# A change to a kernel

A Trainium2 kernel in Tile. Each change is traced through the code before it is run; then its result is given, and at the end why.

## The inputs

The reference program's inputs, by name, type and shape:

~~~text
L0_attn_x: float32 [4, 1024, 256]
L0_attn_wq: float32 [256, 256]
L0_attn_w_down: float32 [256, 128]
L0_attn_wk_up: float32 [128, 256]
L0_attn_wv_up: float32 [128, 256]
L0_attn_wo: float32 [256, 256]
L0_ffn_q_nw: float32 [255, 256]
L0_ffn_q_nb: float32 [255]
L0_ffn_q_w1: float32 [256, 256, 16]
L0_ffn_q_b1: float32 [256, 16]
L0_ffn_q_w2: float32 [256, 16, 256]
L0_ffn_q_b2: float32 [256, 256]
L0_ffn_k_nw: float32 [255, 256]
L0_ffn_k_nb: float32 [255]
L0_ffn_k_w1: float32 [256, 256, 16]
L0_ffn_k_b1: float32 [256, 16]
L0_ffn_k_w2: float32 [256, 16, 256]
L0_ffn_k_b2: float32 [256, 256]
L0_ffn_v_nw: float32 [255, 256]
L0_ffn_v_nb: float32 [255]
L0_ffn_v_w1: float32 [256, 256, 16]
L0_ffn_v_b1: float32 [256, 16]
L0_ffn_v_w2: float32 [256, 16, 256]
L0_ffn_v_b2: float32 [256, 256]
L0_ffn_f_nw: float32 [255, 256]
L0_ffn_f_nb: float32 [255]
L0_ffn_f_w1: float32 [256, 256, 16]
L0_ffn_f_b1: float32 [256, 16]
L0_ffn_f_w2: float32 [256, 16, 256]
L0_ffn_f_b2: float32 [256, 256]
~~~

## The kernel

This version passes the check below.

~~~python
import math
from contextlib import ExitStack
import numpy as np
import concourse.bacc as bacc
import concourse.bass as bass
import concourse.tile as tile
from concourse import mybir
from concourse._compat import with_exitstack
from concourse.bass_utils import run_bass_kernel_spmd
from concourse.bass_types import dram_disjoint_views
from concourse.masks import make_identity, make_upper_triangular
F32 = mybir.dt.float32
BF16 = mybir.dt.bfloat16
I32 = mybir.dt.int32
AF = mybir.ActivationFunctionType
ALU = mybir.AluOpType
AX = mybir.AxisListType
PSUM = bass.MemoryType.PSUM
DRAM = bass.MemoryType.DRAM
P = 128
B, T, E = 4, 1024, 256
NTOK = B * T
NT = NTOK // P
TPB = T // P
KC = E // P
DEPTH = 8
NODES = 2**DEPTH - 1
LEAVES = 2**DEPTH
LW = 16
EPB = P // LW
NBLK = LEAVES // EPB
BLK_LEVEL = 5
NGRP = (NTOK - NBLK) // P + NBLK
GCOL = 64
NSLOT = NGRP * P
FFFS = ("q", "k", "v", "f")
XW = E + len(FFFS)
WROW = E + KC * P + 1
H = 16
HD = E // H
HPAD = 32
LAT = E // 2
PAGE = 64
NEG = -1.0e30
C_JC, C_G, C_B, C_N2, C_EID, C_PID = 0, 32, 96, 128, 256, 257
C_COLS = 258
def bc(ap, axis, n):
    v = ap.unsqueeze(axis)
    shape = list(v.shape)
    shape[axis] = n
    return v.to_broadcast(shape)
@with_exitstack
def macaron_kernel(ctx: ExitStack, tc: tile.TileContext, a: dict, out: bass.AP):
    nc = tc.nc
    const = ctx.enter_context(tc.tile_pool(name="const", bufs=1))
    resid = ctx.enter_context(tc.tile_pool(name="resid", bufs=1))
    dram = ctx.enter_context(tc.tile_pool(name="dram", bufs=1, space=DRAM))
    pbig = ctx.enter_context(tc.tile_pool(name="pbig", bufs=3, space=PSUM))
    psm = ctx.enter_context(tc.tile_pool(name="psm", bufs=2, space=PSUM))
    n_big = [0]
    def big(shape):
        n_big[0] += 1
        return pbig.tile(shape, F32, tag="big", name=f"big{n_big[0]}")
    def sm(shape):
        n_big[0] += 1
        return psm.tile(shape, F32, tag="sm", name=f"sm{n_big[0]}")
    xres = resid.tile([P, NT, E], F32, name="xres")
    xn = None
    ident = const.tile([P, P], F32, name="ident")
    make_identity(nc, ident)
    tri = const.tile([P, P], BF16, name="tri")
    make_upper_triangular(nc, tri, 1.0, diag=False)
    ones = const.tile([P, P], BF16, name="ones")
    nc.gpsimd.memset(ones, 1.0)
    cst = const.tile([P, C_COLS], F32, name="cst")
    nc.sync.dma_start(cst, a["cst"])
    blk_i = const.tile([P, NBLK], BF16, name="blk_i")
    nc.vector.tensor_copy(blk_i, cst[:, C_B : C_B + NBLK])
    node2 = const.tile([P, P], BF16, name="node2")
    nc.vector.tensor_copy(node2, cst[:, C_N2 : C_N2 + P])
    nwT = const.tile([P, KC, len(FFFS), NODES], F32, name="nwT")
    negnb = const.tile([P, len(FFFS), NODES], F32, name="negnb")
    with tc.tile_pool(name="nodes", bufs=2) as np_:
        nb = np_.tile([P, len(FFFS), NODES], F32, name="nb", bufs=1)
        for f, nm in enumerate(FFFS):
            nc.scalar.dma_start(nb[:, f, :], a[f"{nm}_nb"].partition_broadcast(P))
            pt = sm([P, KC, 2 * P])
            for r in range(2):
                n = min(P, NODES - r * P)
                nw = np_.tile([P, E], F32, name="nw")
                nc.sync.dma_start(nw[:n], a[f"{nm}_nw"][r * P : r * P + n, :])
                for c in range(KC):
                    nc.tensor.transpose(
                        pt[:, c, r * P : r * P + n], nw[:n, c * P : (c + 1) * P], ident[:n, :n]
                    )
            nc.vector.tensor_copy(nwT[:, :, f, :], pt[:, :, :NODES])
        nc.vector.tensor_scalar_mul(negnb, nb, -1.0)
    wcat = [dram.tile([NBLK * P, WROW], F32, name=f"wcat_{nm}") for nm in FFFS]
    xs, osrt = [], []
    for nm in FFFS[:3]:
        xs.append(dram.tile([NSLOT, XW], F32, name=f"xs_{nm}"))
        osrt.append(dram.tile([NSLOT, E], F32, name=f"os_{nm}"))
    xs.append(xs[0])
    osrt.append(osrt[0])
    zero = const.tile([P, XW], F32, name="zero")
    nc.vector.memset(zero, 0.0)
    for i in range(3):
        nc.scalar.dma_start(xs[i].rearrange("(g p) c -> p g c", p=P), bc(zero, 1, NGRP))
    def pack_weights(f, wp):
        nm = FFFS[f]
        nc.scalar.dma_start(wcat[f][:, :E], a[f"{nm}_w2"].rearrange("n l d -> (n l) d"))
        b1 = wp.tile([NBLK, P], F32, name=f"b1_{nm}", tag="b1")
        nc.sync.dma_start(b1, a[f"{nm}_b1"].rearrange("(b e) l -> b (e l)", e=EPB))
        pb = sm([P, NBLK])
        nc.tensor.transpose(pb, b1, ident[:NBLK, :NBLK])
        nb_half = P // EPB
        for hf in range(LEAVES // P):
            w1 = wp.tile([P, E, LW], F32, name=f"w1_{nm}{hf}", tag="w1")
            nc.sync.dma_start(w1, a[f"{nm}_w1"][hf * P : (hf + 1) * P])
            wt = wp.tile([P, nb_half, KC * P + 1], F32, name=f"wt_{nm}{hf}", tag="wt")
            nc.scalar.copy(
                wt[:, :, KC * P], pb[:, hf * nb_half : (hf + 1) * nb_half]
            )
            for c in range(KC):
                dst = wt[:, :, c * P : (c + 1) * P].rearrange("p b (e l) -> p l b e", l=LW)
                for l0 in range(0, LW, 4):
                    pw = sm([P, 4, P])
                    for l in range(4):
                        nc.tensor.transpose(pw[:, l, :], w1[:, c * P : (c + 1) * P, l0 + l], ident)
                    nc.scalar.copy(
                        dst[:, l0 : l0 + 4], pw.rearrange("p l (b e) -> p l b e", e=EPB)
                    )
            r0 = hf * nb_half * P
            nc.sync.dma_start(
                wcat[f][r0 : r0 + nb_half * P, E:].rearrange("(b p) c -> p b c", p=P), wt
            )
    def mean_var(pool, src, n, nm):
        mv = pool.tile([P, n, 2], F32, name=nm, tag=nm)
        for i in range(n):
            st = pool.tile([P, 6], F32, name=f"{nm}_st", tag="bn_st")
            nc.vector.bn_stats(st, src[:, i, :])
            nc.vector.bn_aggr(mv[:, i, :], st)
        return mv
    def layernorm(pool, dst, src, n):
        mv = mean_var(pool, src, n, "ln_mv")
        r = pool.tile([P, n], F32, name="ln_r", tag="ln_r")
        nc.vector.tensor_scalar_add(r, mv[:, :, 1], 1e-5)
        nc.scalar.activation(r, r, AF.Sqrt)
        nc.vector.reciprocal(r, r)
        for i in range(n):
            nc.vector.tensor_scalar(
                dst[:, i, :], src[:, i, :], mv[:, i, 0:1], r[:, i : i + 1], ALU.subtract, ALU.mult
            )
    def sd_norm(pool, dst, n):
        mv = mean_var(pool, dst, n, "sd_mv")
        r = pool.tile([P, n], F32, name="sd_r", tag="sd_r")
        nc.scalar.activation(r, mv[:, :, 1], AF.Sqrt, scale=E / (E - 1.0))
        nc.vector.tensor_scalar_add(r, r, 1e-5)
        nc.scalar.activation(r, r, AF.Sqrt)
        nc.vector.reciprocal(r, r)
        for i in range(n):
            nc.vector.tensor_scalar(
                dst[:, i, :], dst[:, i, :], mv[:, i, 0:1], r[:, i : i + 1], ALU.subtract, ALU.mult
            )
    def transposed(pool, src, nm, bufs=None):
        pt = sm([P, KC, P])
        for c in range(KC):
            nc.tensor.transpose(pt[:, c, :], src[:, c * P : (c + 1) * P], ident)
        dst = pool.tile([P, KC, P], F32, name=nm, tag=nm, bufs=bufs)
        nc.scalar.copy(dst, pt)
        return dst
    TB = 4
    def decide(pool, bits, i, t, f0, nf):
        xT = transposed(pool, xn[:, t, :], "xT")
        pl = big([P, 2, 512])
        for half in range((nf + 1) // 2):
            f, n = f0 + 2 * half, min(2, nf - 2 * half)
            for c in range(KC):
                nc.tensor.matmul(
                    pl[:, half, : n * NODES],
                    xT[:, c, :],
                    nwT[:, c, f : f + n, :],
                    start=(c == 0),
                    stop=(c == KC - 1),
                )
            nc.vector.tensor_tensor(
                bits[:, i, 2 * half : 2 * half + n, :],
                pl[:, half, : n * NODES].rearrange("p (f n) -> p f n", n=NODES),
                negnb[:, f : f + n, :],
                ALU.is_gt,
            )
    def follow(pool, bits, t, f0, nf, oh, leaf):
        n = TB * nf
        bt = bits.rearrange("p t f n -> p (t f) n")
        heap = pool.tile([P, n, 2 * P], BF16, name="heap", tag="heap")
        nc.vector.tensor_copy(heap[:, :, 3], bt[:, :, 0])
        nc.vector.tensor_scalar(heap[:, :, 2], bt[:, :, 0], -1.0, 1.0, ALU.mult, ALU.add)
        for d in range(1, DEPTH - 1):
            w = 2**d
            child = heap[:, :, 2 * w : 4 * w].rearrange("p n (w s) -> p n w s", s=2)
            par = heap[:, :, w : 2 * w]
            nc.vector.tensor_tensor(child[:, :, :, 1], par, bt[:, :, w - 1 : 2 * w - 1], ALU.mult)
            nc.vector.tensor_tensor(child[:, :, :, 0], par, child[:, :, :, 1], ALU.subtract)
        last = pool.tile([P, n, P], BF16, name="last", tag="last")
        nc.vector.tensor_tensor(last, bt[:, :, P - 1 : 2 * P - 1], bc(node2, 1, n), ALU.add)
        nc.vector.tensor_tensor(last, last, heap[:, :, P : 2 * P], ALU.mult)
        lf = pool.tile([P, n], F32, name="lf", tag="lf")
        nc.vector.tensor_reduce(lf, last, AX.X, ALU.add)
        hot = heap[:, :, NBLK : 2 * NBLK]
        nc.vector.tensor_copy(
            oh[:, t : t + TB].rearrange("p t f b -> p (t f) b"), hot
        )
        num = pool.tile([P, n, NBLK], BF16, name="num", tag="num")
        nc.vector.tensor_tensor(num, hot, bc(blk_i, 1, n), ALU.mult)
        blk = pool.tile([P, n], F32, name="blk", tag="blk")
        nc.vector.tensor_reduce(blk, num, AX.X, ALU.add)
        nc.vector.tensor_copy(leaf[:, t : t + TB, :], lf.rearrange("p (t f) -> p t f", f=nf))
        nc.vector.scalar_tensor_tensor(
            xn[:, t : t + TB, E + f0 : E + f0 + nf],
            blk.rearrange("p (t f) -> p t f", f=nf),
            -float(EPB),
            lf.rearrange("p (t f) -> p t f", f=nf),
            ALU.mult,
            ALU.add,
        )
    def place(pool, nf, oh, slot, gidx):
        acc = pool.tile([P, NT + 1, nf, NBLK], BF16, name="acc")
        nc.vector.memset(acc[:, 0], 0.0)
        for t in range(NT):
            nc.vector.tensor_tensor(acc[:, t + 1], acc[:, t], oh[:, t], ALU.add)
        pc = sm([P, nf, NBLK])
        nc.tensor.matmul(pc, ones, acc[:, NT], start=True, stop=True)
        cnt = pool.tile([P, nf, NBLK], F32, name="cnt")
        nc.vector.tensor_copy(cnt, pc)
        for f in range(nf):
            m1 = pool.tile([P, NBLK, NT], BF16, name="m1", tag="m1")
            nc.vector.tensor_tensor(
                m1, bc(cnt[:, f, :], 2, NT), bc(cst[:, C_JC : C_JC + NT], 1, NBLK), ALU.is_gt
            )
            ng = pool.tile([P, NBLK], F32, name="ng", tag="ng")
            nc.vector.tensor_reduce(ng, m1, AX.X, ALU.add)
            gend = pool.tile([P, NBLK], F32, name="gend", tag="gend")
            onesf = cst[:, C_B + 1 : C_B + 2].to_broadcast([P, NBLK])
            nc.vector.tensor_tensor_scan(gend, onesf, ng, 0.0, ALU.mult, ALU.add)
            first = pool.tile([P, NBLK], F32, name="first", tag="first")
            nc.vector.tensor_sub(first, gend, ng)
            nc.vector.tensor_scalar_mul(first, first, float(P))
            m2 = pool.tile([P, GCOL, NBLK], BF16, name="m2", tag="m2")
            nc.vector.tensor_tensor(
                m2, bc(cst[:, C_G : C_G + GCOL], 2, NBLK), bc(gend, 1, GCOL), ALU.is_ge
            )
            gb = pool.tile([P, GCOL], F32, name="gb", tag="gb")
            nc.vector.tensor_reduce(gb, m2, AX.X, ALU.add)
            nc.vector.tensor_scalar(gb, gb, float(NBLK - 1), float(P), ALU.min, ALU.mult)
            nc.vector.tensor_scalar(
                gidx[:, f, :], gb, cst[:, C_PID : C_PID + 1], None, ALU.add
            )
            pr = big([P, 2, NT // 2, NBLK])
            for h in range(2):
                ts_ = slice(h * NT // 2, (h + 1) * NT // 2)
                nc.tensor.matmul(pr[:, h], tri, oh[:, ts_, f, :], start=True, stop=False)
                nc.tensor.matmul(pr[:, h], ones, acc[:, ts_, f, :], start=False, stop=True)
            row = pool.tile([P, NT, NBLK], F32, name="row", tag="row")
            nc.vector.tensor_tensor(
                row, pr.rearrange("p h t b -> p (h t) b"), bc(first, 1, NT), ALU.add
            )
            nc.vector.tensor_tensor(row, row, oh[:, :, f, :], ALU.mult)
            sf = pool.tile([P, NT], F32, name="sf", tag="sf")
            nc.vector.tensor_reduce(sf, row, AX.X, ALU.add)
            nc.vector.tensor_copy(slot[:, f, :], sf)
    def scatter(fs, slot):
        views = {f: dram_disjoint_views(xs[f], NT) for f in fs}
        for t in range(NT):
            for i, f in enumerate(fs):
                nc.gpsimd.indirect_dma_start(
                    out=views[f][t],
                    out_offset=bass.IndirectOffsetOnAxis(ap=slot[:, i, t : t + 1], axis=0),
                    in_=xn[:, t, :],
                    in_offset=None,
                )
    def leaves(pool, f, gidx, func):
        def load(g):
            xg = pool.tile([P, XW], F32, name="xg", tag="xg", bufs=4)
            nc.sync.dma_start(xg, xs[f][g * P : (g + 1) * P, :])
            wg = pool.tile([P, WROW], F32, name="wg", tag="wg", bufs=6)
            nc.gpsimd.indirect_dma_start(
                out=wg,
                out_offset=None,
                in_=wcat[f],
                in_offset=bass.IndirectOffsetOnAxis(ap=gidx[:, g : g + 1], axis=0),
            )
            pa = big([P, 2, 4, P])
            for c in range(KC):
                nc.tensor.transpose(pa[:, 0, c, :], xg[:, c * P : (c + 1) * P], ident)
            nc.tensor.transpose(
                pa[:, 0, KC, :], xg[:, E + f : E + f + 1].to_broadcast([P, P]), ident
            )
            xT = pool.tile([P, KC + 1, P], F32, name="xgT", tag="xgT", bufs=3)
            nc.vector.tensor_copy(xT, pa[:, 0, : KC + 1, :])
            return wg, pa, xT
        def hidden(wg, pa, xT):
            ph = pa[:, 1, 0, :]
            for c in range(KC):
                nc.tensor.matmul(
                    ph,
                    wg[:, E + c * P : E + (c + 1) * P],
                    xT[:, c, :],
                    start=(c == 0),
                    stop=(c == KC - 1),
                )
            hid = pool.tile([P, P], F32, name="hid", tag="hid", bufs=3)
            nc.scalar.activation(hid, ph, func, bias=wg[:, WROW - 1 : WROW])
            nc.vector.scalar_tensor_tensor(
                hid, xT[:, KC, :], cst[:, C_EID : C_EID + 1], hid, ALU.is_equal, ALU.mult
            )
            return wg, hid
        def result(g, wg, hid):
            po = sm([P, E])
            nc.tensor.matmul(po, hid, wg[:, :E], start=True, stop=True)
            og = pool.tile([P, E], F32, name="og", tag="og", bufs=4)
            nc.scalar.copy(og, po)
            nc.sync.dma_start(osrt[f][g * P : (g + 1) * P, :], og)
        loaded, hid = {}, {}
        for g in range(NGRP + 2):
            if g < NGRP:
                loaded[g] = load(g)
            if 0 <= g - 1 < NGRP:
                hid[g - 1] = hidden(*loaded.pop(g - 1))
            if g >= 2:
                result(g - 2, *hid.pop(g - 2))
    def fetch(pool, f, i, t, slot, leaf, nm, bufs=3):
        y = pool.tile([P, E], F32, name=f"y_{nm}", tag=f"y_{nm}", bufs=bufs)
        nc.gpsimd.indirect_dma_start(
            out=y,
            out_offset=None,
            in_=osrt[f],
            in_offset=bass.IndirectOffsetOnAxis(ap=slot[:, i, t : t + 1], axis=0),
        )
        b2 = pool.tile([P, E], F32, name=f"b2_{nm}", tag=f"b2_{nm}", bufs=bufs)
        nc.gpsimd.indirect_dma_start(
            out=b2,
            out_offset=None,
            in_=a[f"{FFFS[f]}_b2"],
            in_offset=bass.IndirectOffsetOnAxis(ap=leaf[:, t, i : i + 1], axis=0),
        )
        return y, b2
    def score(pool, qT, kT, i):
        ps = big([P, T])
        for n0 in range(0, T, 512):
            for c in range(KC):
                nc.tensor.matmul(
                    ps[:, n0 : n0 + 512],
                    qT[:, c, i * P : (i + 1) * P],
                    kT[:, c, n0 : n0 + 512],
                    start=(c == 0),
                    stop=(c == KC - 1),
                )
        mx = pool.tile([P, 1], F32, name="mx", tag="mx")
        nc.vector.tensor_reduce(mx, ps, AX.X, ALU.max)
        nc.vector.tensor_scalar_mul(mx, mx, -1.0 / math.sqrt(E))
        pr = pool.tile([P, T], F32, name="pr", tag="pr")
        rs = pool.tile([P, 1], F32, name="rs", tag="rs")
        nc.scalar.activation(pr, ps, AF.Exp, bias=mx, scale=1.0 / math.sqrt(E), accum_out=rs)
        nc.vector.reciprocal(rs, rs)
        return pr, rs
    def weigh(pool, vb, t, pr, rs):
        pt = big([P, TPB, P])
        for j in range(TPB):
            nc.tensor.transpose(pt[:, j, :], pr[:, j * P : (j + 1) * P], ident)
        pT = pool.tile([P, TPB, P], F32, name="pT", tag="pT")
        hb = TPB // 2
        nc.vector.tensor_copy(pT[:, :hb], pt[:, :hb])
        nc.scalar.copy(pT[:, hb:], pt[:, hb:])
        po = sm([P, E])
        for j in range(TPB):
            nc.tensor.matmul(po, pT[:, j, :], vb[:, j, :], start=(j == 0), stop=(j == TPB - 1))
        nc.vector.scalar_tensor_tensor(
            xn[:, t, :E], po, rs, xn[:, t, :E], ALU.mult, ALU.add
        )
    def ffn(first: bool, last: bool):
        nonlocal xn
        fs = (0, 1, 2)
        with ExitStack() as es:
            xnp = es.enter_context(tc.tile_pool(name="xnp", bufs=1))
            xn = xnp.tile([P, NT, XW], F32, name="xn")
            idx = es.enter_context(tc.tile_pool(name="idx", bufs=1))
            slot = idx.tile([P, 3, NT], I32, name="slot")
            leaf = idx.tile([P, NT, 3], I32, name="leaf")
            gidx = idx.tile([P, 3, GCOL], I32, name="gidx")
            slot_f = idx.tile([P, 1, NT], I32, name="slot_f")
            leaf_f = idx.tile([P, NT, 1], I32, name="leaf_f")
            gidx_f = idx.tile([P, 1, GCOL], I32, name="gidx_f")
            oh_f = idx.tile([P, NT, 1, NBLK], BF16, name="oh_f")
            with tc.tile_pool(name="route", bufs=1) as rp:
                oh = rp.tile([P, NT, 3, NBLK], BF16, name="oh")
                with tc.tile_pool(name="head", bufs=2) as hp, ExitStack() as ws:
                    if first:
                        wp = ws.enter_context(tc.tile_pool(name="pack", bufs=2))
                        for f in range(len(FFFS)):
                            pack_weights(f, wp)
                    nc.vector.memset(xn[:, :, E:], 0.0)
                    for t in range(0, NT, TB):
                        if first:
                            for i in range(t, t + TB):
                                nc.sync.dma_start(
                                    xres[:, i, :],
                                    a["x"][i // TPB, (i % TPB) * P : (i % TPB + 1) * P, :],
                                )
                        layernorm(hp, xn[:, t : t + TB, :E], xres[:, t : t + TB, :], TB)
                        sd_norm(hp, xn[:, t : t + TB, :E], TB)
                        bits = hp.tile([P, TB, 3, NODES], BF16, name="bits", tag="bits")
                        for i in range(TB):
                            decide(hp, bits, i, t + i, 0, 3)
                        follow(hp, bits, t, 0, 3, oh, leaf)
                place(rp, 3, oh, slot, gidx)
            scatter(fs, slot)
            with tc.tile_pool(name="leaves", bufs=2) as lp:
                for f in fs:
                    leaves(lp, f, gidx[:, f, :], AF.Relu)
            with tc.tile_pool(name="attn", bufs=2) as ap:
                for b in range(B):
                    qT = ap.tile([P, KC, T], F32, name="qT", tag="qT")
                    kT = ap.tile([P, KC, T], F32, name="kT", tag="kT")
                    vb = ap.tile([P, TPB, E], F32, name="vb", tag="vb")
                    for i in range(TPB):
                        t = b * TPB + i
                        for f, dst in ((0, qT), (1, kT)):
                            y, b2 = fetch(ap, f, f, t, slot, leaf, FFFS[f])
                            nc.vector.tensor_add(y, y, b2)
                            pt = sm([P, KC, P])
                            for c in range(KC):
                                nc.tensor.transpose(pt[:, c, :], y[:, c * P : (c + 1) * P], ident)
                            nc.scalar.copy(dst[:, :, i * P : (i + 1) * P], pt)
                        y, b2 = fetch(ap, 2, 2, t, slot, leaf, "v")
                        nc.vector.tensor_add(vb[:, i, :], y, b2)
                    pr = None
                    for i in range(TPB + 1):
                        ahead = score(ap, qT, kT, i) if i < TPB else None
                        if pr:
                            weigh(ap, vb, b * TPB + i - 1, *pr)
                            if (i - 1) % TB == 0:
                                bits = ap.tile([P, TB, 1, NODES], BF16, name="bits_f", tag="bits_f")
                            decide(ap, bits, (i - 1) % TB, b * TPB + i - 1, 3, 1)
                            if i % TB == 0:
                                follow(ap, bits, b * TPB + i - TB, 3, 1, oh_f, leaf_f)
                        pr = ahead
            with tc.tile_pool(name="route_f", bufs=1) as rp:
                place(rp, 1, oh_f, slot_f, gidx_f)
            scatter((3,), slot_f)
            with tc.tile_pool(name="leaves_f", bufs=2) as lp:
                leaves(lp, 3, gidx_f[:, 0, :], AF.Gelu)
            with tc.tile_pool(name="end", bufs=2) as ep:
                for t in range(NT):
                    y, b2 = fetch(ep, 3, 0, t, slot_f, leaf_f, "f", bufs=4)
                    nc.vector.tensor_add(y, y, b2)
                    nc.vector.tensor_add(y, y, xn[:, t, :E])
                    nc.vector.scalar_tensor_tensor(
                        xres[:, t, :], y, 0.5, xres[:, t, :], ALU.mult, ALU.add
                    )
                    if last:
                        nc.sync.dma_start(
                            out[t // TPB, (t % TPB) * P : (t % TPB + 1) * P, :], xres[:, t, :]
                        )
    def attention():
        QB = 4
        QN = QB * P
        MROW, PROW = HD, HD + 1
        with ExitStack() as es:
            wp = es.enter_context(tc.tile_pool(name="aw", bufs=1))
            ap = es.enter_context(tc.tile_pool(name="mla", bufs=2))
            wq = wp.tile([P, KC, E], F32, name="wq_sb")
            nc.sync.dma_start(wq, a["wq"].rearrange("(c p) n -> p c n", p=P))
            wd = wp.tile([P, KC, LAT], F32, name="wd_sb")
            nc.sync.dma_start(wd, a["w_down"].rearrange("(c p) n -> p c n", p=P))
            wkv = wp.tile([P, 2, E], F32, name="wkv_sb")
            nc.sync.dma_start(wkv[:, 0, :], a["wk_up"])
            nc.sync.dma_start(wkv[:, 1, :], a["wv_up"])
            wo = wp.tile([P, KC, E], F32, name="wo_sb")
            nc.sync.dma_start(wo, a["wo"].rearrange("(c p) n -> p c n", p=P))
            rope = wp.tile([P, TPB, 2, HD], F32, name="rope_sb")
            nc.sync.dma_start(rope, a["rope"])
            kpad = wp.tile([P, H, HPAD], F32, name="kpad")
            qpad = wp.tile([P, H, HPAD], F32, name="qpad")
            mpad = wp.tile([P, H, HPAD], F32, name="mpad")
            for pad in (kpad, qpad, mpad):
                nc.vector.memset(pad, 0.0)
            nc.vector.memset(kpad[:, :, MROW : MROW + 1], 1.0)
            qhide = wp.tile([P, TPB, TPB], F32, name="qhide")
            khide = wp.tile([P, TPB, TPB], F32, name="khide")
            for hide in (qhide, khide):
                nc.vector.memset(hide, 0.0)
            for i in range(TPB):
                nc.vector.memset(qhide[:PAGE, i, i : i + 1], NEG)
                nc.vector.memset(khide[PAGE:, i, i : i + 1], 1.0)
            vpads = []
            for n in range(2):
                v = wp.tile([P, TPB, H, HPAD], F32, name=f"vpad{n}")
                nc.gpsimd.memset(v, 0.0)
                nc.gpsimd.memset(v[:, :, :, HD : HD + 1], 1.0)
                vpads.append(v)
            def rotate(dst, src, i):
                s2 = src.rearrange("p h (w s) -> p h w s", s=2)
                tmp = ap.tile([P, H, HD], F32, name="rtmp", tag="rtmp")
                t2 = tmp.rearrange("p h (w s) -> p h w s", s=2)
                sn = rope[:, i, 1, :].rearrange("p (w s) -> p w s", s=2)
                nc.vector.tensor_tensor(dst[:, :, :HD], src, bc(rope[:, i, 0, :], 1, H), ALU.mult)
                for s in range(2):
                    nc.vector.tensor_tensor(
                        t2[:, :, :, s], s2[:, :, :, 1 - s], bc(sn[:, :, s], 1, H), ALU.mult
                    )
                nc.gpsimd.tensor_add(dst[:, :, :HD], dst[:, :, :HD], tmp)
                hide = qhide if dst is qpad else khide
                nc.gpsimd.tensor_copy(dst[:, :, PROW : PROW + TPB], bc(hide[:, i, :], 1, H))
            def heads_out(src):
                pt = sm([P, H // 4, P])
                for hg in range(H // 4):
                    nc.tensor.transpose(
                        pt[:, hg, :],
                        src[:, 4 * hg : 4 * hg + 4, :].rearrange("p h d -> p (h d)"),
                        ident,
                    )
                return pt
            mv = wp.tile([P, NT, 2], F32, name="mv")
            for t in range(NT):
                st = ap.tile([P, 6], F32, name="bn_st", tag="bn_st")
                nc.vector.bn_stats(st, xres[:, t, :])
                nc.vector.bn_aggr(mv[:, t, :], st)
            rstd = wp.tile([P, NT], F32, name="rstd")
            nc.vector.tensor_scalar_add(rstd, mv[:, :, 1], 1e-5)
            nc.scalar.activation(rstd, rstd, AF.Sqrt)
            nc.vector.reciprocal(rstd, rstd)
            qTs, kTs = {}, {}
            def prepare(b, i):
                v, t = vpads[b % 2], b * TPB + i
                if i == 0:
                    qTs[b] = ap.tile([P, H // 4, T], F32, name="qTh", tag="qTh")
                    kTs[b] = ap.tile([P, H // 4, T], F32, name="kTh", tag="kTh")
                z = ap.tile([P, E], F32, name="z", tag="z")
                nc.vector.tensor_scalar(
                    z, xres[:, t, :], mv[:, t, 0:1], rstd[:, t : t + 1], ALU.subtract, ALU.mult
                )
                zT = transposed(ap, z, "zT")
                yield
                pl = sm([LAT, P])
                for c in range(KC):
                    nc.tensor.matmul(
                        pl, wd[:, c, :], zT[:, c, :], start=(c == 0), stop=(c == KC - 1)
                    )
                lat = ap.tile([LAT, P], F32, name="lat", tag="lat")
                nc.scalar.copy(lat, pl)
                yield
                pq = sm([P, H, HD])
                for c in range(KC):
                    nc.tensor.matmul(
                        pq, zT[:, c, :], wq[:, c, :], start=(c == 0), stop=(c == KC - 1)
                    )
                rotate(qpad, pq, i)
                yield
                pk = sm([P, 2, H, HD])
                nc.tensor.matmul(pk, lat, wkv, start=True, stop=True)
                rotate(kpad, pk[:, 0], i)
                nc.scalar.copy(v[:, i, :, :HD], pk[:, 1])
                yield
                nc.scalar.copy(qTs[b][:, :, i * P : (i + 1) * P], heads_out(qpad))
                yield
                nc.scalar.copy(kTs[b][:, :, i * P : (i + 1) * P], heads_out(kpad))
            mxs = {}
            def largest(b, i, hg, c):
                qT, kT, w = qTs[b], kTs[b], (i + 1) * P
                if (b, i) not in mxs:
                    mxs[b, i] = ap.tile([P, 2, H], F32, name="mxh", tag="mxh")
                n0 = 512 * c
                n = min(512, w - n0)
                ps = [big([P, 2, 512]) for _ in range(2)]
                for u in range(4):
                    r = HPAD * u
                    nc.tensor.matmul(
                        ps[u // 2][:, u % 2, :n],
                        qT[r : r + HPAD, hg, i * P : (i + 1) * P],
                        kT[r : r + HPAD, hg, n0 : n0 + n],
                        start=True,
                        stop=True,
                    )
                for k in range(2):
                    h = 4 * hg + 2 * k
                    nc.vector.tensor_reduce(
                        mxs[b, i][:, c, h : h + 2], ps[k][:, :, :n], AX.X, ALU.max
                    )
                return 4 * n / 960.0 + 0.3
            def guard(b, i):
                mx = mxs.pop((b, i))
                if i >= QB:
                    nc.vector.tensor_max(mx[:, 0], mx[:, 0], mx[:, 1])
                nc.gpsimd.tensor_scalar_mul(mpad[:, :, MROW], mx[:, 0], -1.0)
                yield
                q = qTs[b][:, :, i * P : (i + 1) * P]
                nc.vector.tensor_tensor(q, heads_out(mpad), q, ALU.add)
                if i % QB == QB - 1:
                    done.add((b, i // QB))
            def weights(b, qb, hg, j, pTs):
                qT, kT = qTs[b], kTs[b]
                off = max(0, (j - QB * qb) * P)
                ps = [big([P, 2, 512]) for _ in range(2)]
                for u in range(4):
                    r = HPAD * u
                    nc.tensor.matmul(
                        ps[u // 2][:, u % 2, off:],
                        kT[r : r + HPAD, hg, j * P : (j + 1) * P],
                        qT[r : r + HPAD, hg, qb * QN + off : (qb + 1) * QN],
                        start=True,
                        stop=True,
                    )
                for pair in range(2):
                    pT = ap.tile([P, 2, QN], F32, name="pTh", tag="pTh", bufs=6)
                    nc.scalar.activation(
                        pT[:, :, off:], ps[pair][:, :, off:], AF.Exp, scale=1.0 / math.sqrt(HD)
                    )
                    pTs[j, pair] = pT
            def weigh(b, qb, hg, j, pTs, acc):
                off = max(0, (j - QB * qb) * P)
                for pair in range(2):
                    pT = pTs.pop((j, pair))
                    for u in range(2):
                        r = HPAD * (2 * pair + u)
                        nc.tensor.matmul(
                            acc[r : r + HPAD, off:],
                            vpads[b % 2][:, j, 4 * hg + 2 * pair + u, :],
                            pT[:, u, off:],
                            start=(j == 0),
                            stop=(j == QB * qb + QB - 1),
                        )
            def finish(b, i, ou, n):
                pt = sm([P, H, HPAD])
                for hg in range(H // 4):
                    nc.tensor.transpose(
                        pt[:, 4 * hg : 4 * hg + 4, :].rearrange("p h d -> p (h d)"),
                        ou[:, hg, n * P : (n + 1) * P],
                        ident,
                    )
                rs = ap.tile([P, H], F32, name="rsh", tag="rsh")
                nc.vector.reciprocal(rs, pt[:, :, HD])
                o = ap.tile([P, H, HD], F32, name="o", tag="o")
                nc.vector.tensor_tensor(o, pt[:, :, :HD], bc(rs, 2, HD), ALU.mult)
                yield 1.5
                oT = transposed(ap, o.rearrange("p h d -> p (h d)"), "oT")
                yield 0.5
                px = sm([P, E])
                for c in range(KC):
                    nc.tensor.matmul(
                        px, oT[:, c, :], wo[:, c, :], start=(c == 0), stop=(c == KC - 1)
                    )
                t = b * TPB + i
                nc.vector.tensor_add(xres[:, t, :], px, xres[:, t, :])
            done = set()
            def scores_stream():
                tiles = [(b, i) for b in range(B) for i in range(TPB)]
                for _ in prepare(*tiles[0]):
                    pass
                guarding = iter(())
                for (b, i), after in zip(tiles, [*tiles[1:], None]):
                    ahead = prepare(*after) if after else iter(())
                    touched = after[0] if after else b
                    yield touched, 0.0
                    for hg in range(H // 4):
                        for c in range(-(-(i + 1) * P // 512)):
                            cost = largest(b, i, hg, c)
                            yield touched, cost
                            next(ahead, None)
                            if hg:
                                next(guarding, None)
                            yield touched, 0.5
                    for _ in ahead:
                        yield touched, 0.5
                    for _ in guarding:
                        pass
                    guarding = guard(b, i)
                    next(guarding)
                    if i % QB == QB - 1:
                        yield touched, 0.1
                        for _ in guarding:
                            pass
            def weights_stream():
                for b in range(B):
                    for qb in range(TPB // QB):
                        yield (b, qb), 0.0
                        ou = ap.tile([P, H // 4, QN], F32, name="ou", tag="ou", bufs=1)
                        for hg in range(H // 4):
                            acc = sm([P, QN])
                            pTs = {}
                            last = QB * qb + QB - 1
                            for j in range(last + 2):
                                if j <= last:
                                    off = max(0, (j - QB * qb) * P)
                                    weights(b, qb, hg, j, pTs)
                                    yield (b, qb), 4 * (QN - off) / 1200.0 + 0.5
                                if j:
                                    weigh(b, qb, hg, j - 1, pTs, acc)
                            nc.scalar.copy(ou[:, hg, :], acc)
                        for n in range(QB):
                            for cost in finish(b, QB * qb + n, ou, n):
                                yield (b, qb), cost
            ss, ws = scores_stream(), weights_stream()
            ts = tw = 0.0
            s_now, w_now = next(ss, None), next(ws, None)
            at = {}
            while s_now or w_now:
                ready = w_now and w_now[0] in done
                held = s_now and w_now and s_now[0] > w_now[0][0] + 1
                if ready and (not s_now or held or tw <= ts):
                    tw = max(tw, at.setdefault(w_now[0], ts)) + w_now[1]
                    w_now = next(ws, None)
                else:
                    ts += s_now[1]
                    s_now = next(ss, None)
    ffn(first=True, last=False)
    attention()
    ffn(first=False, last=True)
def _constants():
    p = np.arange(P, dtype=np.float32)[:, None]
    cst = np.zeros((P, C_COLS), np.float32)
    cst[:, C_JC : C_JC + NT] = np.arange(NT) * P
    cst[:, C_G : C_G + GCOL] = np.arange(GCOL)
    cst[:, C_B : C_B + NBLK] = np.arange(NBLK)
    cst[:, C_N2 : C_N2 + P] = np.arange(P) * 2
    cst[:, C_EID : C_EID + 1] = p // LW
    cst[:, C_PID : C_PID + 1] = p
    inv = 1.0 / 10000.0 ** (np.arange(0, HD, 2, dtype=np.float32) / HD)
    ang = np.outer(np.arange(T, dtype=np.float32), inv)
    cos, sin = np.cos(ang).astype(np.float32), np.sin(ang).astype(np.float32)
    tab = np.stack([np.repeat(cos, 2, 1), np.stack([-sin, sin], -1).reshape(T, HD)], 1)
    rope = np.ascontiguousarray(tab.reshape(TPB, P, 2, HD).transpose(1, 0, 2, 3))
    return {"cst": cst, "rope": rope}
_NAMES = {f"L0_attn_{n}": n for n in ("x", "wq", "w_down", "wk_up", "wv_up", "wo")}
_NAMES |= {
    f"L0_ffn_{f}_{n}": f"{f}_{n}" for f in FFFS for n in ("nw", "nb", "w1", "b1", "w2", "b2")
}
def kernel(**inputs):
    nc = bacc.Bacc("TRN2", target_bir_lowering=False, num_devices=1)
    arrays = {short: np.ascontiguousarray(inputs[name]) for name, short in _NAMES.items()}
    arrays |= _constants()
    aps = {
        n: nc.dram_tensor(f"in_{n}", v.shape, mybir.dt.from_np(v.dtype), kind="ExternalInput").ap()
        for n, v in arrays.items()
    }
    out = nc.dram_tensor("out_0", (B, T, E), F32, kind="ExternalOutput").ap()
    with tile.TileContext(nc) as tc:
        macaron_kernel(tc, aps, out)
    r = run_bass_kernel_spmd(nc, [{f"in_{n}": v for n, v in arrays.items()}], core_ids=[0])
    return r.results[0]["out_0"]
~~~

## The check

Each version is built for the chip and then run in the instruction-level simulator with its race detector on. The run must end, and the outputs must be finite and agree with the reference within bounds. A version can fail by a data race, a semaphore race, a deadlock, NaN or inf, wrong values, a read of memory that it has not written, or a refusal by the build. The simulator fills memory that was never written with NaN and refuses most reads of bytes that still belong to an earlier tile. Tile gives a tile its slot at its first write; tiles of one tag take their slots in the order in which the code first writes them, while other ready work may be reordered; a deadlock over slots is found when the kernel is built.

## Change 1, to the kernel above

~~~diff
--- before.py
+++ after.py
@@ -1,5 +1,6 @@
 import math
-from contextlib import ExitStack
+from contextlib import ExitStack, contextmanager
+from itertools import chain
 import numpy as np
 import concourse.bacc as bacc
 import concourse.bass as bass
@@ -55,15 +56,22 @@
     const = ctx.enter_context(tc.tile_pool(name="const", bufs=1))
     resid = ctx.enter_context(tc.tile_pool(name="resid", bufs=1))
     dram = ctx.enter_context(tc.tile_pool(name="dram", bufs=1, space=DRAM))
-    pbig = ctx.enter_context(tc.tile_pool(name="pbig", bufs=3, space=PSUM))
-    psm = ctx.enter_context(tc.tile_pool(name="psm", bufs=2, space=PSUM))
+    psum = {}
+    @contextmanager
+    def banks(wide):
+        with (
+            tc.tile_pool(name="pbig", bufs=3 if wide else 6, space=PSUM) as pbig,
+            tc.tile_pool(name="psm", bufs=2, space=PSUM) as psm,
+        ):
+            psum.update(big=pbig, sm=psm)
+            yield
     n_big = [0]
     def big(shape):
         n_big[0] += 1
-        return pbig.tile(shape, F32, tag="big", name=f"big{n_big[0]}")
+        return psum["big"].tile(shape, F32, tag="big", name=f"big{n_big[0]}")
     def sm(shape):
         n_big[0] += 1
-        return psm.tile(shape, F32, tag="sm", name=f"sm{n_big[0]}")
+        return psum["sm"].tile(shape, F32, tag="sm", name=f"sm{n_big[0]}")
     xres = resid.tile([P, NT, E], F32, name="xres")
     xn = None
     ident = const.tile([P, P], F32, name="ident")
@@ -80,7 +88,7 @@
     nc.vector.tensor_copy(node2, cst[:, C_N2 : C_N2 + P])
     nwT = const.tile([P, KC, len(FFFS), NODES], F32, name="nwT")
     negnb = const.tile([P, len(FFFS), NODES], F32, name="negnb")
-    with tc.tile_pool(name="nodes", bufs=2) as np_:
+    with tc.tile_pool(name="nodes", bufs=2) as np_, banks(True):
         nb = np_.tile([P, len(FFFS), NODES], F32, name="nb", bufs=1)
         for f, nm in enumerate(FFFS):
             nc.scalar.dma_start(nb[:, f, :], a[f"{nm}_nb"].partition_broadcast(P))
@@ -381,6 +389,7 @@
         nonlocal xn
         fs = (0, 1, 2)
         with ExitStack() as es:
+            es.enter_context(banks(True))
             xnp = es.enter_context(tc.tile_pool(name="xnp", bufs=1))
             xn = xnp.tile([P, NT, XW], F32, name="xn")
             idx = es.enter_context(tc.tile_pool(name="idx", bufs=1))
@@ -466,6 +475,7 @@
         QN = QB * P
         MROW, PROW = HD, HD + 1
         with ExitStack() as es:
+            es.enter_context(banks(False))
             wp = es.enter_context(tc.tile_pool(name="aw", bufs=1))
             ap = es.enter_context(tc.tile_pool(name="mla", bufs=2))
             wq = wp.tile([P, KC, E], F32, name="wq_sb")
@@ -565,28 +575,25 @@
                 yield
                 nc.scalar.copy(kTs[b][:, :, i * P : (i + 1) * P], heads_out(kpad))
             mxs = {}
-            def largest(b, i, hg, c):
+            def largest(b, i, hg, c, pair):
                 qT, kT, w = qTs[b], kTs[b], (i + 1) * P
                 if (b, i) not in mxs:
                     mxs[b, i] = ap.tile([P, 2, H], F32, name="mxh", tag="mxh")
                 n0 = 512 * c
                 n = min(512, w - n0)
-                ps = [big([P, 2, 512]) for _ in range(2)]
-                for u in range(4):
-                    r = HPAD * u
+                for u in range(2 * pair, 2 * pair + 2):
+                    r, h = HPAD * u, 4 * hg + u
+                    ps = big([P, 512])
                     nc.tensor.matmul(
-                        ps[u // 2][:, u % 2, :n],
+                        ps[:, :n],
                         qT[r : r + HPAD, hg, i * P : (i + 1) * P],
                         kT[r : r + HPAD, hg, n0 : n0 + n],
                         start=True,
                         stop=True,
                     )
-                for k in range(2):
-                    h = 4 * hg + 2 * k
                     nc.vector.tensor_reduce(
-                        mxs[b, i][:, c, h : h + 2], ps[k][:, :, :n], AX.X, ALU.max
-                    )
-                return 4 * n / 960.0 + 0.3
+                        mxs[b, i][:, c, h : h + 1], ps[:, :n], AX.X, ALU.max
+                    )
             def guard(b, i):
                 mx = mxs.pop((b, i))
                 if i >= QB:
@@ -595,27 +602,24 @@
                 yield
                 q = qTs[b][:, :, i * P : (i + 1) * P]
                 nc.vector.tensor_tensor(q, heads_out(mpad), q, ALU.add)
-                if i % QB == QB - 1:
-                    done.add((b, i // QB))
-            def weights(b, qb, hg, j, pTs):
+            def weights(b, qb, hg, j, pair, pTs):
                 qT, kT = qTs[b], kTs[b]
                 off = max(0, (j - QB * qb) * P)
-                ps = [big([P, 2, 512]) for _ in range(2)]
-                for u in range(4):
-                    r = HPAD * u
+                pT = ap.tile([P, 2, QN], F32, name="pTh", tag="pTh", bufs=6)
+                for u in range(2):
+                    r = HPAD * (2 * pair + u)
+                    ps = big([P, 512])
                     nc.tensor.matmul(
-                        ps[u // 2][:, u % 2, off:],
+                        ps[:, off:],
                         kT[r : r + HPAD, hg, j * P : (j + 1) * P],
                         qT[r : r + HPAD, hg, qb * QN + off : (qb + 1) * QN],
                         start=True,
                         stop=True,
                     )
-                for pair in range(2):
-                    pT = ap.tile([P, 2, QN], F32, name="pTh", tag="pTh", bufs=6)
                     nc.scalar.activation(
-                        pT[:, :, off:], ps[pair][:, :, off:], AF.Exp, scale=1.0 / math.sqrt(HD)
-                    )
-                    pTs[j, pair] = pT
+                        pT[:, u, off:], ps[:, off:], AF.Exp, scale=1.0 / math.sqrt(HD)
+                    )
+                pTs[j, pair] = pT
             def weigh(b, qb, hg, j, pTs, acc):
                 off = max(0, (j - QB * qb) * P)
                 for pair in range(2):
@@ -651,7 +655,6 @@
                     )
                 t = b * TPB + i
                 nc.vector.tensor_add(xres[:, t, :], px, xres[:, t, :])
-            done = set()
             def scores_stream():
                 tiles = [(b, i) for b in range(B) for i in range(TPB)]
                 for _ in prepare(*tiles[0]):
@@ -659,59 +662,58 @@
                 guarding = iter(())
                 for (b, i), after in zip(tiles, [*tiles[1:], None]):
                     ahead = prepare(*after) if after else iter(())
-                    touched = after[0] if after else b
-                    yield touched, 0.0
                     for hg in range(H // 4):
                         for c in range(-(-(i + 1) * P // 512)):
-                            cost = largest(b, i, hg, c)
-                            yield touched, cost
+                            largest(b, i, hg, c, 0)
+                            yield
+                            largest(b, i, hg, c, 1)
                             next(ahead, None)
                             if hg:
                                 next(guarding, None)
-                            yield touched, 0.5
+                            yield
                     for _ in ahead:
-                        yield touched, 0.5
+                        pass
                     for _ in guarding:
                         pass
                     guarding = guard(b, i)
                     next(guarding)
                     if i % QB == QB - 1:
-                        yield touched, 0.1
                         for _ in guarding:
                             pass
             def weights_stream():
+                ways_out = iter(())
                 for b in range(B):
                     for qb in range(TPB // QB):
-                        yield (b, qb), 0.0
                         ou = ap.tile([P, H // 4, QN], F32, name="ou", tag="ou", bufs=1)
                         for hg in range(H // 4):
                             acc = sm([P, QN])
                             pTs = {}
                             last = QB * qb + QB - 1
-                            for j in range(last + 2):
-                                if j <= last:
-                                    off = max(0, (j - QB * qb) * P)
-                                    weights(b, qb, hg, j, pTs)
-                                    yield (b, qb), 4 * (QN - off) / 1200.0 + 0.5
+                            for j in range(last + 1):
+                                weights(b, qb, hg, j, 1, pTs)
+                                yield
+                                weights(b, qb, hg, j, 0, pTs)
                                 if j:
                                     weigh(b, qb, hg, j - 1, pTs, acc)
+                                next(ways_out, None)
+                                yield
+                            weigh(b, qb, hg, last, pTs, acc)
                             nc.scalar.copy(ou[:, hg, :], acc)
-                        for n in range(QB):
-                            for cost in finish(b, QB * qb + n, ou, n):
-                                yield (b, qb), cost
+                        for _ in ways_out:
+                            pass
+                        ways_out = chain(*[finish(b, QB * qb + n, ou, n) for n in range(QB)])
+                for _ in ways_out:
+                    pass
+            LAG = 64
             ss, ws = scores_stream(), weights_stream()
-            ts = tw = 0.0
-            s_now, w_now = next(ss, None), next(ws, None)
-            at = {}
-            while s_now or w_now:
-                ready = w_now and w_now[0] in done
-                held = s_now and w_now and s_now[0] > w_now[0][0] + 1
-                if ready and (not s_now or held or tw <= ts):
-                    tw = max(tw, at.setdefault(w_now[0], ts)) + w_now[1]
-                    w_now = next(ws, None)
-                else:
-                    ts += s_now[1]
-                    s_now = next(ss, None)
+            for n in range(384 + LAG):
+                if n < 384:
+                    next(ss)
+                if n >= LAG:
+                    next(ws)
+            for stream in (ss, ws):
+                for _ in stream:
+                    pass
     ffn(first=True, last=False)
     attention()
     ffn(first=False, last=True)
~~~

### Trace

1. Hunks in order.
- Imports: `contextmanager` and `chain` are added.
- `banks(wide)` opens `pbig` (3 slots, or 6) and `psm` (2 slots); `big` and `sm` look the pool up in `psum`.
- `banks(True)` wraps the node setup and each `ffn`; `banks(False)` wraps `attention`.
- `largest` takes `pair`; each head gets its own `[P, 512]` tile and its own reduce into one column of `mxh`.
- `guard` no longer fills `done`.
- `weights` takes `pair`; it uses one-bank tiles, one `pTh` and two activations.
- `scores_stream` loses its costs and yields twice per `(hg, c)`.
- `weights_stream` yields twice per `j`; `finish` of a query block becomes `ways_out`, advanced during the next block.
- The driver is now a fixed count of 384 with `LAG = 64`.

2. PSUM space. Wide: 3 slots of `[P, 2, 512]` F32 take 4 KiB each, which is 6 banks, plus 2 for `sm`, giving 8. Narrow: 6 slots of 2 KiB plus 2 gives 8 again. In `attention` every `big` call is now `[P, 512]`. In `ffn` the largest shapes, `[P, T]`, `[P, TPB, P]` and `[P, 2, NT // 2, NBLK]` among them, are 4 KiB under `banks(True)`. The space fits exactly.

3. Is a pool used before it exists? `pt = sm([P, KC, 2 * P])` sits inside `banks(True)`; `pack_weights` is called inside `ffn`, after its `enter_context`. Names resolve when called.

4. Row tiles. The Trainium skill's PSUM page warns that TensorE writes from different row tiles into one bank x quadrant collide. In `largest`, u = 0..3 start at partitions 0, 32, 64, 96 and each gets its own bank. A reused slot is released only after its reduce or activation. In `weigh`, head 2*pair+u writes `acc[r : r + HPAD]`, a separate quadrant, contracting over all 128 rows. The bank split opens no conflict.

5. Values in `largest`. Columns `h = 4 * hg + u` cover 0..15; chunk c=1 exists for i >= 4, and `guard` merges it only when `i >= QB`. Each column is written before it is read. In `weights`, `pT[:, u, off:]` is written for both u, and `weigh` reads the same range. With pair 1 and pair 0 of j plus both of j-1, at most four of six `pTh` tiles are live.

6. Counts. Scores per batch: tiles 0..3 give 4*1*2 = 8 yields each, tiles 4..7 give 16 each: 32 + 64 = 96, and 384 over four batches. Weights per batch: 4*4*2 = 32 for qb=0 and 4*8*2 = 64 for qb=1, again 96. The constants agree.

7. Does each block find its guarded q? Block (0,0) starts at n=64, when `ss` has had 65 calls; the guard of tile 3 runs in call 33. Block (0,1) starts in `ws` call 33, n=96; `ss` call 97 just before it runs the guard of tile 7. Block (1,1) starts at n=192 after `ss` call 193. Block (3,1) starts at n=384, where `if n < 384` is false. `ss` has had only 384 calls, and the guard of (3,7) needs call 385, which runs in the drain loop. So tile (3,7) is scored with column `MROW` still 0 and no maximum subtracted. Softmax is unchanged by that shift; only an overflow of `Exp` would show it, and the input scale is not printed. This is a real slip of uncertain effect.

8. Reuse of `qTh` and `vpads`. Batch 2 is prepared during tile (1,7), from about n=176; batch 0's weights ended at about n=160. These buffers turn over without trouble.

9. `ways_out` and `ou`. The line `ou = ap.tile([P, H // 4, QN], F32, name="ou", tag="ou", bufs=1)` gives one slot. The new tile's first write is `nc.scalar.copy(ou[:, hg, :], acc)` at hg=0. The old tile's last read is the first segment of `finish` for n=3. Is that segment issued before the copy? The chain advances thus: call 1 f0 part 1; 2 f0 part 2; 3 f0 part 3 and f1 part 1; 4 f1 part 2; 5 f1 part 3 and f2 part 1; 6 f2 part 2; 7 f2 part 3 and f3 part 1; 8 f3 part 2.

10. From qb=0 to qb=1: hg=0 has 8 values of j, hence 8 calls. Call 7 holds the last read, so the copy comes after it.

11. From (0,1) to (1,0): hg=0 has 4 values of j, hence 4 calls. The copy into the new `ou` is written while f2 and f3 still have to read the old one. The flush `for _ in ways_out` stands after the whole hg loop and does not help. The copy needs the sole `ou` slot, which is released only after call 7.

12. Can reordering rescue it? Other ready work may go ahead of the copy, so the `sm` slots decide. The acc of hg=0 (acc0) holds slot A until the copy has read it. At hg=1, j=0, call 5 uses slot B for the `px` of f1 and then the `pt` of f2, each released in turn. At j=1, `weigh(b, qb, hg, j - 1, pTs, acc)` stands before `next(ways_out, None)`, so acc1 makes its first write and takes B. acc1 is held until its own copy to `ou[:, 1, :]`, which needs the same missing `ou` slot.

13. Call 6 then needs an `sm` tile in `transposed` for f2. A is held by acc0, B by acc1. Call 7, with the last reads of the old `ou`, comes later in the same tag's order and also needs an `sm` tile. The cycle is: new `ou` waits for f3's transposes, these wait for an `sm` slot, the slot waits for the copy of acc0 or acc1, and both copies wait for the new `ou`. Tiles of one tag are first written in code order, so f3's tile cannot overtake acc1. `sm` tiles from `prepare` and `guard` only add demand.

14. Weighing. The slot cycle at (1,0) holds on every schedule and is met while the kernel is being built, before any value exists. The late guard of (3,7) could show only in a run, and only by overflow. The forecast is a deadlock over slots between `ou` (one slot) and `sm` (two slots).

Verdict before the run: it deadlocks (chance of passing: 4 in 100).

### Result

The version deadlocked.

~~~text
DeadlockException: Deadlock detected!
Tile z_14537 (needed by I-14538, InstTensorScalarPtr from kernel.py::549) is waiting for a slot of tag 'z' (without tag= or offset=, a tile's tag is its name) of pool 'mla' (bufs=2); all of that tag's slots are held by z_14039, z_14345.
Tile ou_13659 (needed by I-13849, InstTensorCopy from kernel.py::701) is waiting for a slot of tag 'ou' (without tag= or offset=, a tile's tag is its name) of pool 'mla' (bufs=1); all of that tag's slots are held by ou_12322.
Tile sm1570_13926 (needed by I-13927, InstMatmult from kernel.py::176) is waiting for a slot of tag 'sm' of pool 'psm' (bufs=2); all of that tag's slots are held by sm1508_13660, sm1551_13850.
Tile pTh_14143 (needed by I-14146, InstActivation from kernel.py::619) is waiting for a slot of tag 'pTh' (without tag= or offset=, a tile's tag is its name) of pool 'mla' (bufs=6); all of that tag's slots are held by pTh_14024, pTh_14046, pTh_14063, pTh_14081, pTh_14098, pTh_14126.
Tile big1634_14195 (needed by I-14196, InstMatmult from kernel.py::587) is waiting for a slot of tag 'big' of pool 'pbig' (bufs=6); all of that tag's slots are held by big1622_14144, big1623_14147, big1627_14166, big1628_14169, big1632_14189, big1633_14192.
If the tiles on a line above must be live at the same time, raise bufs= for their tag or give some of them another tag.
  line 748, in kernel: with tile.TileContext(nc) as tc:
~~~

## Trying a fix

Steps 11 to 13 hold: `ou_13659` waits at line 701 on `ou_12322`; `sm1508_13660` and `sm1551_13850` are the accumulators blocking `sm1570_13926` at line 176. Old `ou` reads must precede the first copy. Step 7's late guard of (3,7) is mended too.

~~~diff
--- before.py
+++ after.py
@@ -699,7 +699,7 @@
                                 yield
                             weigh(b, qb, hg, last, pTs, acc)
+                            for _ in ways_out:
+                                pass
                             nc.scalar.copy(ou[:, hg, :], acc)
-                        for _ in ways_out:
-                            pass
                         ways_out = chain(*[finish(b, QB * qb + n, ou, n) for n in range(QB)])
                 for _ in ways_out:
@@ -708,6 +708,6 @@
             ss, ws = scores_stream(), weights_stream()
             for n in range(384 + LAG):
-                if n < 384:
-                    next(ss)
+                if n <= 384:
+                    next(ss, None)
                 if n >= LAG:
                     next(ws)
~~~

The flush at `hg` = 0 now ends every old `ou` read before the new tile's first write, while one accumulator holds an `sm` slot and the other slot turns over. Later flushes are empty. A second `ou` slot would cost 8 KiB on a nearly full SBUF; this adds none. `pTh` needs four of six, `qTh` turns over in time, and call 385 guards (3,7) before its weights. The remaining risk is an unseen fault in the re-entered PSUM pools. Chance of passing: 90 in 100.

The patched version passed the check.

The run confirms that draining `ways_out` before the copy cures the slot ring for the check; the patched version was not run on a chip. It gives up some of the postponement: in hg=0 of a qb=0 block, everything after the fourth call is written in one stretch. Calling `next(ways_out, None)` twice per `j` there would also reach call 7 in time. The driver hunk follows from the counts, but no run tested it alone.

## Why change 1 failed

The rule comes from the printed check: a tile takes its slot at its first write, and tiles of one tag do so in code order. With one slot, every read of the old `ou` therefore has to stand in the code before the new tile's first write, unless those reads can go ahead without a slot that the waiting work holds. The kernel before the change was safe because it ran every `finish` of a block before the next `ou`.

On a chip. The build stops while the instructions are being ordered, so no program exists and nothing reaches a chip.

The trace in hindsight. The forecast of the trace was right. Steps 9 to 13 decided it: seven calls to the last read of the old `ou`, four available in hg=0 of (1,0), both `sm` slots held by accumulators.

Step 7's second fault recounts correctly: block (3,1) starts at n=384, after 384 calls of `ss`, while the guard of (3,7) needs call 385. The patched version makes that call before the block's weights. Steps 7 and 14 are too narrow where they name only an overflow of `Exp`: in a row whose scores are all very low, every `Exp` would underflow to zero, and the reciprocal of the zero sum would not be finite. The failing version never ran, and in the patched version both hunks went in together.

To carry over. When the reads of a single-slot tile are postponed into the next round of a loop, count the calls up to the last read against the calls before the next tile's first write, for the shortest round. If the write comes first, check whether the postponed reads need slots of another tag that the waiting work already holds.
